# A change to a kernel

A Trainium2 kernel in raw Bass. Each change is traced through the code before it is run; then its result is given, and at the end why.

## The inputs

From the reference program:

~~~python
kernel_name = 'mk_xattn_seq_d4_seqx_r2_4c1af9'
~~~

The reference program's inputs, by name, type and shape:

~~~text
x: float32 [8, 512, 512]
ctx_2048: float32 [8, 512, 1024]
mask_S_fk1: float32 [512]
mask_S_fk0: float32 [512]
L0_xattn_Wq: float32 [512, 1024]
L0_xattn_Wk: float32 [1024, 1024]
L0_xattn_Wv: float32 [1024, 1024]
L0_xattn_Wo: float32 [1024, 512]
L0_xattn_bo: float32 [512]
L0_xattn_token_indices_A: int32 [2]
L0_xattn_token_indices_B: int32 [2]
L1_xattn_wq: float32 [512, 512]
L1_xattn_wk: float32 [1024, 128]
L1_xattn_wv: float32 [1024, 128]
L1_xattn_wo: float32 [512, 512]
L1_xattn_norm_w: float32 [512]
L2_xattn_wq: float32 [512, 512]
L2_xattn_wk: float32 [1024, 128]
L2_xattn_wv: float32 [1024, 128]
L2_xattn_wo: float32 [512, 512]
L2_xattn_norm_w: float32 [512]
L3_xattn_wq: float32 [512, 512]
L3_xattn_wk: float32 [1024, 128]
L3_xattn_wv: float32 [1024, 128]
L3_xattn_wo: float32 [512, 512]
L3_xattn_norm_w: float32 [512]
~~~

## The kernel

This version passes the check below. Parts that the changes do not touch are left out, as marked.

~~~python
from contextlib import ExitStack, contextmanager
import concourse.bass as bass
from concourse import mybir
P = 128
W = 512
F32 = mybir.dt.float32
F32R = mybir.dt.float32r
I32 = mybir.dt.int32
ALU = mybir.AluOpType
ACT = mybir.ActivationFunctionType
AX = mybir.AxisListType
B = 8
C = 512
CT = 1024
S = 512
INNER0 = 1024
INNER = 512
KV = 128
LAYERS = 3
PROJ = INNER0 + LAYERS * KV
KT = S // P
# ... lines 22 to 30 left out
def project_contexts(nc, ctx_t, wk, wv, k_scratch, v_scratch, first, bias, bias_rows):
# ... lines 32 to 36 left out
    VB = KT * VP
# ... lines 38 to 41 left out
    START = [("c", 0), ("w", 0), *(("c", j) for j in range(1, NCH)), *(("w", n) for n in range(1, 5))]
    EARLY = 5
    LAST_RAW = RAW - 1
    BANKS = 4
    V_BANK = 2 * KB % BANKS
    with ExitStack() as mem:
        def sb(n, shape, dt):
            return mem.enter_context(nc.sbuf_tensor(f"{name}_{n}", shape, dt))
        def sem(n):
            return mem.enter_context(nc.semaphore(f"{name}_{n}"))
# ... lines 52 to 69 left out
        ps = mem.enter_context(nc.psum_tensor(f"{name}_ps", [P, BANKS, W], F32))
# ... lines 71 to 93 left out
        def start_place(kind, i):
            at = START.index((kind, i))
            return at % RAW, at // RAW + 1
# ... lines 97 to 108 left out
        def width(n):
            return W if n // KT < 2 else LAYERS * KV
# ... lines 111 to 126 left out
        def _(sp):
# ... lines 128 to 135 left out
            for at, (kind, i) in enumerate(START):
                if at >= RAW:
                    before, j = START[at - RAW]
# ... lines 139 to 161 left out
            def values(bb, last):
                for par in range(2):
                    b = bb * 2 + par
                    for n in range(VB):
                        w = width(n)
                        sp.wait_ge(v_taken, b * VB + n + 1)
                        sp.dma_start(v_scratch[b, n % KT][:, n // KT * W:n // KT * W + w],
# ... lines 169 to 194 left out
        def _(act):
# ... lines 196 to 208 left out
            def keys(bb, last):
                for par in range(2):
                    b = bb * 2 + par
                    for n in range(KB):
# ... lines 213 to 215 left out
                        act.activation(out[m % 2][:, 0, :], ps[:, m % BANKS, :], ACT.Copy).then_inc(k_hi, 1)
# ... lines 217 to 221 left out
            def values(bb, last):
                for par in range(2):
                    b = bb * 2 + par
                    for n in range(VB):
# ... lines 226 to 228 left out
                        act.activation(as_f32(out[n % 2][:, 0, 0:w]), ps[:, v_bank(n), 0:w], ACT.Copy).then_inc(v_taken, 1)
# ... lines 230 to 243 left out
        def _(dve):
# ... lines 245 to 259 left out
            def keys(bb, last):
                for par in range(2):
                    b = bb * 2 + par
                    for n in range(KB):
                        m = par * KB + n
                        dve.wait_ge(k_hi, b * KB + n + 1)
                        dve.tensor_tensor(out[m % 2][:, 1, :], ps[:, m % BANKS, :], as_f32(out[m % 2][:, 0, :]),
# ... lines 267 to 315 left out
        def _(pe):
            def behind(taken, at, distance):
                if not isinstance(at, int) or at >= distance:
                    pe.wait_ge(taken, at - distance + 1)
            def keys(bb, last):
                for par in range(2):
                    b = bb * 2 + par
                    for n in range(KB):
                        m = par * KB + n
                        behind(k_taken, b * KB + n, 2 if m < 2 else BANKS)
                        for k in range(KC):
# ... lines 327 to 330 left out
                            for i, (w, c) in enumerate(((w_hi, c_hi), (w_hi, c_lo), (w_lo, c_hi))):
                                done = pe.matmul(ps[:, m % BANKS, :], w[:, k, n * P:(n + 1) * P], c[par][:, k, :],
                                                 start=(k == 0 and i == 0), stop=(k == KC - 1 and i == 2))
                        done.then_inc(k_done, 1)
            def values(bb, last):
                for par in range(2):
                    b = bb * 2 + par
                    for n in range(VB):
                        w, t, c0 = width(n), n % KT, n // KT * W
# ... lines 340 to 345 left out
                        for k in range(KC):
                            if n == 0 and k % 2 == 0:
                                pe.wait_ge(c_split, (B + b) * NCH + k // 2 + 1)
                            for i, (c, v) in enumerate(((c_hi, w_hi), (c_hi, w_lo), (c_lo, w_hi))):
                                done = pe.matmul(ps[:, v_bank(n), 0:w], c[par][:, k, t * P:(t + 1) * P],
# ... lines 351 to 355 left out
class Kind:
    def __init__(self, layers, inner, head, shared_kv):
        self.layers = layers
        self.d = head
        self.T = inner // P
        self.H = P // head
        self.shared = shared_kv
        self.PASS = 4 * head // P
        self.NS = self.H // 2 * KT
        self.M = self.H * QT
        self.KHEADS = 1 if shared_kv else self.H
        assert self.M == 2 * self.NS and self.T % RING == 0
RING = 4
AHEAD = 3
def attention_layers(nc, name, kind, x_in, x_out, k_scratch, v_scratch, wq, wo, shared, norm_w=None,
                     bias=None):
    L, d, T, H, NS, M, PASS = kind.layers, kind.d, kind.T, kind.H, kind.NS, kind.M, kind.PASS
    N = L * B
# ... lines 374 to 376 left out
    PRE = (KT - 1, KT - 1) if has_norm else (KT,)
# ... lines 378 to 381 left out
    LEAD = M + (12 if has_norm else 2)
    PLACES = (10, 10, M, M, 12) if has_norm else (M,) * T + (0,)
    FIRST = [sum(PLACES[:t]) for t in range(T + 1)]
    PERIOD = T * M
# ... lines 386 to 395 left out
    with ExitStack() as mem:
        def sb(n, shape, dt):
            return mem.enter_context(nc.sbuf_tensor(f"{name}_{n}", shape, dt))
        def sem(n):
            return mem.enter_context(nc.semaphore(f"{name}_{n}"))
# ... lines 401 to 410 left out
        q_ops = sb("q_ops", [P, RING, H, PASS, S], F32R)
        k_ops = sb("k_ops", [P, RING, kind.KHEADS, PASS, S], F32R)
        v = sb("v", [P, KT, P], F32)
        probs = sb("probs", [P, NS, 2, S], F32)
# ... lines 415 to 431 left out
        ps = mem.enter_context(nc.psum_tensor(f"{name}_ps", [P, 8, W], F32))
# ... lines 433 to 458 left out
        q_taken = sem("q_taken")
# ... lines 460 to 465 left out
        reduced = sem("reduced")
        turned = sem("turned")
        shifted = sem("shifted")
        scored = sem("scored")
        exped = sem("exped")
# ... lines 471 to 483 left out
        def bank(i):
            return ps[:, i, :]
        def q_bank(t, early):
            return bank((QB, TURNB, OUTB)[t] if early else QB)
        def max_bank(p):
            return MAXB[p % PERIOD]
        def last_use(b, p):
            return max(m for m in range(p - PERIOD, p) if max_bank(m) == b)
        def max_count(it, p):
            return it * PERIOD + LEAD + p + 1
        def max_place(it, p):
            u, n = divmod(LEAD + p, M)
# ... lines 496 to 514 left out
        def _(sp):
            def load_k(it, t, n=None):
                s = t % RING
                b, l = (0, 0) if n is None else (n % B, n // B)
                for i, part in enumerate((0, 1, 0)):
                    at = (i * d) % P
                    dst = as_f32(k_ops[at:at + d, s, :, (i * d) // P, :])
# ... lines 522 to 527 left out
            def load_q(it, t):
                s = t % RING
                sp.wait_ge(q_lo, it * T + t + 1)
                for h in range(H):
                    for i, part in enumerate((qn_lo, qn_hi, qn_hi)):
                        at = (i * d) % P
                        sp.dma_start(as_f32(q_ops[at:at + d, s, h, (i * d) // P, :]),
# ... lines 535 to 548 left out
            else:
# ... lines 550 to 554 left out
                q_rows = as_f32(q_ops[:, :, :, PASS - 1, :]).rearrange("p s h n -> p (s h) n")
                k_rows = as_f32(k_ops[:, :, :, PASS - 1, :]).rearrange("p s h n -> p (s h) n")
# ... lines 557 to 579 left out
            for it in range(N):
                nxt = (it + 1) % N
                for t in range(T):
                    sp.wait_ge(scored, 1 + (it * T + t) * NS)
                    it_q, t_q = place(it, t + AHEAD)
                    load_k(it_q, t_q, it if t + AHEAD < T else nxt)
                    if t == LOAD_AT:
# ... lines 587 to 593 left out
                        else:
                            with sp.If(it < N - 1):
# ... lines 596 to 622 left out
                    if not kind.shared:
                        sp.wait_ge(pv, 1 + (it * T + t + 1) * KT)
# ... lines 625 to 627 left out
                if kind.shared:
                    sp.wait_ge(pv, 1 + (it + 1) * (T * KT))
# ... lines 630 to 639 left out
            for i in range(RES):
                sp.wait_ge(stored[i], 1 + N * UR * DMA)
            sp.wait_ge(x_in_s, (N + 1 + EARLIER) * DMA)
# ... lines 643 to 645 left out
            for t in range(AHEAD):
                sp.wait_ge(k_in[t], ring_count(N, t) * (3 * DMA))
                sp.wait_ge(q_in[t], ring_count(N, t) * (3 * H * DMA))
            sp.wait_ge(v_in, (N + 1 if kind.shared else N * T + 1) * DMA)
        @block.gpsimd
        def _(pool):
            for credit in (scored, pv, normed, den_taken, out_taken, *stored):
# ... lines 653 to 663 left out
            if not has_norm:
                pool.wait_ge(consts, 2)
                pool.memset(as_f32(k_ops[X0:SHIFT, :, :, PASS - 1, :]), 0.0).then_inc(consts, 1)
                pool.wait_ge(consts, 3)
                pool.memset(as_f32(k_ops[SHIFT:P, :, :, PASS - 1, :]), 1.0).then_inc(consts, 1)
# ... lines 669 to 672 left out
            def sum_probs(it, t):
                for i in range(1, max(PRE)):
                    for hp in (hp for hp in range(H // 2) if i < PRE[hp]):
                        n = i * (H // 2) + hp
                        if i > 1:
                            pool.wait_ge(summed, (it * T + t) * SUMS + n - H + 1)
                        pool.wait_ge(exped, (it * T + t) * NS + n + 1)
                        pool.tensor_tensor(sums[:, hp], (probs if i == 1 else sums)[:, hp], probs[:, n], ALU.add)\
# ... lines 681 to 697 left out
            for it in range(N):
# ... lines 699 to 718 left out
        def _(act):
# ... lines 720 to 739 left out
            def round_q(it, t, first=False, early=False):
                if has_norm:
                    act.wait_ge(q_taken, it * T + t + 1)
# ... lines 743 to 751 left out
            def shift(it, t):
                act.wait_ge(turned, it * T + t + 1)
                for h in range(H):
                    ins = act.activation(q_ops[SHIFT:SHIFT + 1, t % RING, h, PASS - 1, :],
                                         ps[32 * h:32 * h + 1, TURNB, :], ACT.Copy)
                ins.then_inc(shifted, 1)
            def take_denominators(it, t):
# ... lines 759 to 763 left out
                act.activation(stage[:, t % 2, :], bank(DENB), ACT.Copy).then_inc(den_taken, 1)
            def take_outputs(it, t):
                act.wait_ge(pv, 1 + (it * T + t + 1) * KT)
                act.wait_ge(normed, 1 + it * T + t)
                act.activation(out_raw[:, :], bank(OUTB), ACT.Copy).then_inc(out_taken, 1)
# ... lines 769 to 780 left out
            for it in range(N):
                for t in range(T):
                    for s in range(NS):
                        act.wait_ge(scored, 1 + (it * T + t) * NS + s + 1)
                        act.activation(probs[:, s], ps[:, 2 * (s % 2):2 * (s % 2) + 2, :], ACT.Exp)\
                            .then_inc(exped, 1)
                        if t == SPLIT_AT and s in ((3,) if has_norm else (0, 2)):
                            round_x(it + 1, 0 if has_norm else s // 2)
                        if has_norm and t == T - 1 and s == NS - 1:
                            squares(it + 2)
                        if has_norm and t == 1 and s == NS - 1:
                            act.wait_ge(q_taken, (it + 1) * T)
# ... lines 793 to 795 left out
                        if has_norm and t > 0 and s == NS // 2:
# ... lines 797 to 799 left out
                        if not has_norm and t in WO_AT and s == NS // 2:
                            with act.If(it == 0):
                                round_chunk(HALF + WO_AT.index(t), 0, WO_AT.index(t) + 1)
                        if has_norm and t == 0 and s == NS // 2:
                            with act.If(it % B == 0):
                                round_chunk(1, 0, 2 * (it // B) + 2)
                        if has_norm and t == SPLIT_AT and s == NS // 2:
# ... lines 807 to 822 left out
        def _(dve):
            dve.memset(max_cols[:, :, :], 0.0).then_inc(consts_v, 1)
            dve.memset(ones[:, :], 1.0).then_inc(consts_v, 1)
            dve.memset(as_f32(q_ops[X0:P, :, :, PASS - 1, :]), 0.0).then_inc(consts_v, 1)
            if has_norm:
                dve.memset(as_f32(k_ops[SHIFT:P, :, :, PASS - 1, :]), 1.0).then_inc(consts_v, 1)
# ... lines 829 to 839 left out
            def mean_square(n):
                dve.wait_ge(ssum_done, n + 1)
                dve.tensor_scalar(ms[:, 0, :], bank(SUMB), 1.0 / C, EPS, ALU.mult, ALU.add).then_inc(ms_step, 1)
# ... lines 843 to 847 left out
            def take_q(it, t, first=False, early=False):
                if has_norm:
# ... lines 850 to 853 left out
                    dve.tensor_tensor(qf[:, :], q_bank(t, early), inv[:, :], ALU.mult).then_inc(q_taken, 1)
# ... lines 855 to 858 left out
            def reduce_max(it, p):
                it_m, t, n = max_place(it, p)
                dve.wait_ge(smax, max_count(it, p))
                col = n % QT + 32 * (n // QT)
                dve.tensor_reduce(max_cols[:, t % 2, col:col + 1], bank(max_bank(p)),
                                  AX.X, ALU.max, negate=True).then_inc(reduced, 1)
# ... lines 865 to 876 left out
            def normalise(it, t):
                dve.wait_ge(recip_done, (it * T + t + 1) * PARTS)
                dve.tensor_tensor(stage[:, t % 2, :], bank(OUTB), stage[:, t % 2, :], ALU.mult).then_inc(normed, 1)
# ... lines 880 to 888 left out
            def add_result(it, o):
# ... lines 890 to 892 left out
                if has_norm:
                    ins = dve.tensor_tensor(results[:, o % RES, :], bank(OB[o]), x_res[:, o % RS, :], ALU.add)
                else:
                    ins = dve.scalar_tensor_tensor(out=results[:, o % RES, :], in0=bank(OB[o]),
# ... lines 897 to 899 left out
            def grouped_tile(it, t):
                p, main = FIRST[t], (8, 10, M, M)[t]
                for i in range(main):
                    reduce_max(it, p + i)
# ... lines 904 to 916 left out
                if t == 0:
                    reduce_max(it, p + main)
                reciprocals(it, t, range(2, 3))
                if t == 0:
                    reduce_max(it, p + main + 1)
                take_q(*place(it, t + AHEAD))
                reciprocals(it, t, range(3, PARTS))
            def head_tile(it, t):
                p = FIRST[t]
                for i in range(M - 2):
                    reduce_max(it, p + i)
                    if t in WO_AT and i == M // 2:
# ... lines 929 to 935 left out
                reduce_max(it, p + M - 2)
                reduce_max(it, p + M - 1)
                take_q(*place(it, t + AHEAD))
            for p in range(-LEAD, 0):
                reduce_max(0, p)
            for it in range(N):
# ... lines 942 to 952 left out
                if has_norm:
                    for i in range(5):
                        reduce_max(it, FIRST[T] + i)
                    add_result(it, 0)
                    reduce_max(it, FIRST[T] + 5)
                    add_result(it, 1)
                    for i in range(6, 9):
                        reduce_max(it, FIRST[T] + i)
                    add_result(it, 2)
                    for i in range(9, 12):
                        reduce_max(it, FIRST[T] + i)
# ... lines 964 to 968 left out
        def _(pe):
            bank_q = q_taken if has_norm else q_lo
            def sum_squares(n, parts=1):
                pe.wait_ge(sq_step, (n + 1) * SQ)
                for k in range(parts):
                    last = pe.matmul(bank(SUMB), ones[:, :], sq[:, k, :], start=(k == 0), stop=(k == parts - 1))
# ... lines 975 to 987 left out
            def maxima(it, p):
# ... lines 989 to 995 left out
                if last_use(max_bank(p), p) >= -LEAD:
                    pe.wait_ge(reduced, max_count(it, last_use(max_bank(p), p)))
                pe.matmul(bank(max_bank(p)), q_ops[0:SHIFT, s, h, PASS - 1, q * P:(q + 1) * P],
                          k_ops[0:SHIFT, s, k_head(h), PASS - 1, :], start=True, stop=True).then_inc(smax, 1)
            def turn(it, t):
                pe.wait_ge(reduced, (it * T + t + 1) * M)
                for q in range(QT):
                    last = pe.transpose(ps[:, TURNB, q * P:(q + 1) * P], max_cols[:, t % 2, q:q + P], ident[:, :])
                last.then_inc(turned, 1)
            def scores(it, t, n):
                s, kt, hp = t % RING, n // (H // 2), n % (H // 2)
# ... lines 1007 to 1012 left out
                if n >= 2:
                    pe.wait_ge(exped, (it * T + t) * NS + n - 1)
                for j in range(2):
                    h = 2 * hp + j
                    for p in range(PASS):
                        last = pe.matmul(bank(2 * (n % 2) + j), k_ops[:, s, k_head(h), p, kt * P:(kt + 1) * P],
                                         q_ops[:, s, h, p, :], start=(p == 0), stop=(p == PASS - 1))
                last.then_inc(scored, 1)
            def outputs(it, t, kt):
                if kt == 0:
                    if kind.shared:
                        if t == 0:
                            pe.wait_ge(v_in, (it + 1) * DMA)
                    else:
                        pe.wait_ge(v_in, (it * T + t + 1) * DMA)
                    pe.wait_ge(normed if has_norm else out_taken, 1 + it * T + t)
                pe.wait_ge(exped, (it * T + t) * NS + (kt + 1) * (H // 2))
                for h in range(H):
                    c0 = (t if kind.shared else h) * d
                    last = pe.matmul(ps[h * d:(h + 1) * d, OUTB, :], v[:, kt, c0:c0 + d],
                                     probs[:, kt * (H // 2) + h // 2, h % 2, :],
                                     start=(kt == 0), stop=(kt == KT - 1), skip_group_check=True)
                last.then_inc(pv, 1)
            def denominators(it, t):
                late = range(PRE[0], KT)
                for kt in late:
                    for h in range(H):
                        pe.matmul(ps[h * d:(h + 1) * d, DENB, :], ones[:, 0:d],
                                  probs[:, kt * (H // 2) + h // 2, h % 2, :], start=(kt == late[0]), stop=False,
                                  skip_group_check=True)
                pe.wait_ge(summed, (it * T + t + 1) * SUMS)
                for h in range(H):
                    last = pe.matmul(ps[h * d:(h + 1) * d, DENB, :], ones[:, 0:d], sums[:, h // 2, h % 2, :],
                                     start=(len(late) == 0), stop=True, skip_group_check=True)
                last.then_inc(den_done, 1)
            def project_out(it, o, tiles):
# ... lines 1049 to 1052 left out
                for t in tiles:
                    for i, (w, a) in enumerate(((wo_hi, a_hi), (wo_hi, a_lo), (wo_lo, a_hi))):
                        last = pe.matmul(bank(OB[o]), w[:, t, o * P:(o + 1) * P], a[:, t, :],
# ... lines 1056 to 1072 left out
            for p in range(-LEAD, 0):
                maxima(0, p)
                if p == M - 1 - LEAD:
                    turn(0, 0)
            def free_q(it, t):
                p = FIRST[t + 1] - (2 if not has_norm or t == 0 else 0)
                pe.wait_ge(reduced, max_count(it, last_use(QB, p)))
            def light_tile(it, t):
# ... lines 1081 to 1090 left out
                outputs(it, t, 0)
# ... lines 1092 to 1094 left out
                outputs(it, t, 1)
# ... lines 1096 to 1098 left out
                outputs(it, t, 2)
# ... lines 1100 to 1102 left out
                outputs(it, t, 3)
# ... lines 1104 to 1112 left out
            def full_tile(it, t):
# ... lines 1114 to 1125 left out
                outputs(it, t, 0)
# ... lines 1127 to 1129 left out
                outputs(it, t, 1)
# ... lines 1131 to 1136 left out
                outputs(it, t, 2)
                maxima(it, p + 12)
                maxima(it, p + 13)
                outputs(it, t, 3)
# ... lines 1141 to 1146 left out
            def head_tile(it, t):
                p = FIRST[t]
                for n in range(NS):
                    scores(it, t, n)
                    maxima(it, p + n)
                for i in range(NS, M - 2):
                    maxima(it, p + i)
                for kt in range(KT):
                    outputs(it, t, kt)
# ... lines 1156 to 1159 left out
                maxima(it, p + M - 2)
                project_q(*place(it, t + AHEAD), tiles=range(2, CK))
                maxima(it, p + M - 1)
            for it in range(N):
# ... lines 1164 to 1201 left out
                    pe.wait_ge(o_lo, (it + 1) * T)
                    for o in range(CK - 1):
                        project_out(it, o, range(T - 2, T))
                    project_out(it, CK - 1, range(T))
def grouped_layers(nc, name, x_out, k_scratch, v_scratch, wq, wo, shared, norm_w):
    L, d, T, H, NS, M = LAYERS, 32, INNER // P, 4, 8, 16
    N, G = L * B, L * B * T
    scale = d ** -0.5
    LATE = KT - 1
    SUMS = (LATE - 1) * (H // 2)
    PARTS = 4
    SQ, MS = CK, 1 + PARTS
    LEAD = M + 6
# ... lines 1215 to 1221 stand in the diff
        def sem(n):
            return mem.enter_context(nc.semaphore(f"{name}_{n}"))
        wq_hi, wq_lo = (w[:, :, 0:T * P] for w in shared["wq"])
        x_hi, x_lo = shared["x"]
        x_raw = shared["x_raw"]
        wo_hi, wo_lo = (w[:, :, T * P:T * P + C] for w in shared["wq"])
        w_raw = sb("w_raw", [P, CK, T * P], F32)
        nw = sb("nw", [P, CK], F32)
        sq = sb("sq", [P, CK, S], F32)
        ms = sb("ms", [P, 2, S], F32)
        inv = sb("inv", [P, S], F32)
        qf = sb("qf", [P, S], F32)
        qn_hi = sb("qn_hi", [P, S], F32R)
        qn_lo = sb("qn_lo", [P, S], F32R)
        q_ops = sb("q_ops", [P, RING, H, S], F32R)
        k_ops = sb("k_ops", [P, RING, S], F32R)
        v = sb("v", [P, 2, KT, P], F32)
        probs = sb("probs", [P, NS, 2, S], F32)
# ... lines 1240 to 1249 left out
        ps = mem.enter_context(nc.psum_tensor(f"{name}_ps", [P, 8, W], F32))
# ... lines 1251 to 1264 left out
        q_taken = sem("q_taken")
# ... lines 1266 to 1271 left out
        reduced = sem("reduced")
        turned = sem("turned")
        shifted = sem("shifted")
        scored = sem("scored")
        exped = sem("exped")
# ... lines 1277 to 1285 left out
        o_proj = sem("o_proj")
        res_in = [sem(f"res_in{i}") for i in range(2)]
        added = sem("added")
        stored = [sem(f"stored{i}") for i in range(2)]
        def bank(i):
            return ps[:, i, :]
        def at(it, t):
            return it + t // T, t % T
        def tile_no(it, t):
            return it * T + t
        def there(it, t):
            return not isinstance(it, int) or 0 <= it * T + t < G
        def q_bank(it, t):
# ... lines 1299 to 1306 stand in the diff
            return it * T + t - LAG, it + (t - LAG) // T, (t - LAG) % T
        def ring_uses(it):
            return it + 1
        def wait(engine, semaphore, value):
            if not isinstance(value, int) or value > 0:
                engine.wait_ge(semaphore, value)
        def pairs(engine, batch):
            for it in range(N):
                batch(it, it % 2)
        def where(engine, it, par, r, work):
            if isinstance(it, int):
                if it % B == r:
                    work()
# ... lines 1320 to 1324 left out
        def _(sp):
            def load_k(it, t):
                s = t % RING
                for i, part in enumerate((0, 1, 0)):
                    sp.dma_start(as_f32(k_ops[i * d:(i + 1) * d, s, :]),
                                 k_scratch[it % B, INNER0 // P + it // B, part][t * d:(t + 1) * d, :])\
                        .then_inc(k_in[s], DMA)
            def load_q(it, t):
                s = t % RING
                sp.wait_ge(q_lo, tile_no(it, t) + 1)
                for h in range(H):
                    for i, part in enumerate((qn_lo, qn_hi, qn_hi)):
                        sp.dma_start(as_f32(q_ops[i * d:(i + 1) * d, s, h, :]),
# ... lines 1338 to 1348 left out
            def load_residual(it, t):
                n, b, o = out_block(it, t)
                wait(sp, added, n - 1)
                sp.dma_start(x_res[:, (t + 1) % 2, :], x_out[b % B][o * P:(o + 1) * P, :])\
                    .then_inc(res_in[(t + 1) % 2], DMA)
            def store(it, t):
                n, b, o = out_block(it, t)
                sp.wait_ge(added, n + 1)
                sp.dma_start(x_out[b % B][o * P:(o + 1) * P, :], results[:, (t + 1) % 2, :])\
                    .then_inc(stored[(t + 1) % 2], DMA)
            def batch(it, par):
                def next_wq():
                    sp.wait_ge(w_split, 2 * ((it + 2) // B))
                    load_wq((it + 2) // B)
                def this_wo():
                    sp.wait_ge(w_split, 2 * (it // B) + 1)
                    load_wo(it // B)
                for t in range(T):
                    if there(it, t + AHEAD):
                        wait(sp, scored, tile_no(it, t) * NS)
                        load_k(*at(it, t + AHEAD))
                    if there(it, t - LAG):
                        load_residual(it, t)
                    if there(it, t - LAG - 1):
                        store(it, t - 1)
                    if t == 1 and there(it, 2 * T):
                        sp.wait_ge(x_split, (it + 2) * CK)
                        load_x(it + 2)
                    if t == 1 and there(it, T):
                        wait(sp, pv, it * T * KT)
                        load_v(it + 1, 1 - par)
                    if t == 2:
                        where(sp, it, par, 0, this_wo)
                    if t == 3 and there(it, 2 * T):
                        where(sp, it, par, B - 2, next_wq)
                    if there(it, t + AHEAD):
                        load_q(*at(it, t + AHEAD))
                    if isinstance(it, int) and it == N - 1 and t == 0:
                        sp.wait_ge(x_split, N * CK)
                        load_x(N - 1)
# ... lines 1389 to 1397 left out
            load_residual(N, 0)
            store(N - 1, T - 1)
            store(N, 0)
            for o in range(CK):
                sp.wait_ge(added, G - CK + o + 1)
                sp.dma_start(x_out[B - 1][o * P:(o + 1) * P, :], sq[:, o, :]).then_inc(stored[0], DMA)
            sp.wait_ge(stored[0], ((G - CK) // 2 + CK) * DMA)
            sp.wait_ge(stored[1], (G - CK) // 2 * DMA)
        @block.gpsimd
        def _(pool):
            pool.sem_inc(x_in, DMA)
            pool.sem_inc(x_rounded, 2)
            pool.sem_inc(x_split, CK)
            pool.sem_inc(sq_step, SQ - 1)
            pool.memset(ident[:, :], 0.0).then_inc(consts, 1)
            pool.wait_ge(consts, 1)
            pool.affine_select(out=ident[:, :], in_=ident[:, :], compare_op=ALU.not_equal, fill=1.0, base=0,
                               pattern=[[-1, P]], channel_multiplier=1).then_inc(consts, 1)
            def sum_squares(n):
                for k in range(1, CK):
                    pool.wait_ge(sq_step, n * SQ + k)
                    pool.tensor_tensor(sq[:, 0, :], sq[:, 0, :], sq[:, k, :], ALU.add).then_inc(sq_step, 1)
            def sum_probs(it, t, n):
# ... lines 1421 to 1427 stand in the diff
                pool.wait_ge(q_hi, tile_no(it, t) + 1)
                pool.tensor_tensor(qn_lo[:, :], qf[:, :], as_f32(qn_hi[:, :]), ALU.subtract).then_inc(q_lo, 1)
            def normalise(it, t):
                g = tile_no(it, t)
                pool.wait_ge(recip_done, (g + 1) * PARTS)
                pool.wait_ge(out_taken, g + 1)
                pool.tensor_tensor(stage[:, t % 2, :], out_raw[:, :], stage[:, t % 2, :], ALU.mult).then_inc(normed, 1)
            def rest_output(it, t, par):
                pool.wait_ge(o_hi, tile_no(it, t) + 1)
                pool.tensor_tensor(a_lo[:, par, t, :], stage[:, t % 2, :], as_f32(a_hi[:, par, t, :]), ALU.subtract)\
                    .then_inc(o_lo, 1)
            def batch(it, par):
                for t in range(T):
                    if there(it, t - 2):
                        rest_output(*at(it, t - 2), par if t >= 2 else 1 - par)
# ... lines 1443 to 1448 left out
                    if there(it, t + AHEAD):
                        rest_q(*at(it, t + AHEAD))
                    sum_probs(it, t, 4)
                    sum_probs(it, t, 5)
                    if there(it, t - 1):
                        normalise(*at(it, t - 1))
# ... lines 1455 to 1457 left out
            rest_output(N - 1, T - 2, 1)
            normalise(N - 1, T - 1)
            rest_output(N - 1, T - 1, 1)
        @block.scalar
        def _(act):
# ... lines 1463 to 1482 left out
                act.activation(inv[:, :], ms[:, 1, :], ACT.Sqrt, scale=scale * scale).then_inc(inv_done, 1)
            def round_q(it, t):
                g = tile_no(it, t)
                act.wait_ge(q_taken, g + 1)
                it_p, t_p = at(it, t - 1)
                if there(it_p, t_p):
                    act.wait_ge(q_in[t_p % RING], ring_uses(it_p) * (3 * H * DMA))
                act.activation(qn_hi[:, :], qf[:, :], ACT.Copy).then_inc(q_hi, 1)
            def shift(it, t, half):
                act.wait_ge(turned, tile_no(it, t) + 1)
                for h in range(2 * half, 2 * half + 2):
                    last = act.activation(q_ops[SHIFT:SHIFT + 1, t % RING, h, :],
                                          ps[32 * h:32 * h + 1, turn_bank(it, t), :], ACT.Copy)
# ... lines 1496 to 1505 stand in the diff
                wait(act, normed, g)
                act.activation(out_raw[:, :], bank(OUTB), ACT.Copy).then_inc(out_taken, 1)
            def take_denominators(it, t):
                g = tile_no(it, t)
                act.wait_ge(den_done, g + 1)
                wait(act, o_lo, g - 1)
                act.activation(stage[:, t % 2, :], bank(FB), ACT.Copy).then_inc(den_taken, 1)
            def round_output(it, t, par):
                act.wait_ge(normed, tile_no(it, t) + 1)
                act.activation(a_hi[:, par, t, :], stage[:, t % 2, :], ACT.Copy).then_inc(o_hi, 1)
            def batch(it, par):
                for t in range(T):
                    exponential(it, t, 0)
                    if there(it, t - 2):
                        round_output(*at(it, t - 2), par if t >= 2 else 1 - par)
                    if there(it, t - 1):
                        take_outputs(*at(it, t - 1))
                        take_denominators(*at(it, t - 1))
# ... lines 1524 to 1528 left out
                    if t == 1 and there(it, T):
                        act.wait_ge(q_taken, (it + 1) * T)
# ... lines 1531 to 1533 left out
                    if there(it, t + AHEAD):
                        round_q(*at(it, t + AHEAD))
# ... lines 1536 to 1545 left out
                    if there(it, t + 1):
                        shift(*at(it, t + 1), 0)
                    exponential(it, t, 7)
                    if there(it, t + 1):
                        shift(*at(it, t + 1), 1)
# ... lines 1551 to 1558 left out
            round_output(N - 1, T - 2, 1)
            take_outputs(N - 1, T - 1)
            take_denominators(N - 1, T - 1)
            round_output(N - 1, T - 1, 1)
        @block.vector
        def _(dve):
            dve.memset(max_cols[:, :, :], 0.0).then_inc(consts_v, 1)
            dve.memset(ones[:, :], 1.0).then_inc(consts_v, 1)
            dve.memset(as_f32(q_ops[SHIFT:P, :, :, :]), 0.0).then_inc(consts_v, 1)
            dve.memset(as_f32(k_ops[SHIFT:P, :, :]), 1.0).then_inc(consts_v, 1)
# ... lines 1569 to 1579 left out
            def mean_square(n, from_bank):
                dve.wait_ge(ssum_done, n + 1)
                dve.tensor_scalar(ms[:, 0, :], bank(from_bank), 1.0 / C, EPS, ALU.mult, ALU.add).then_inc(ms_step, 1)
# ... lines 1583 to 1585 left out
                    dve.wait_ge(ms_step, MS * n + 1)
                dve.reciprocal(ms[:, 1, i * w:(i + 1) * w], ms[:, 0, i * w:(i + 1) * w]).then_inc(ms_step, 1)
            def take_q(it, t):
                g = tile_no(it, t)
                dve.wait_ge(q_proj, g + 1)
                wait(dve, q_lo, g)
                dve.wait_ge(inv_done, it + 1)
                dve.tensor_tensor(qf[:, :], q_bank(it, t), inv[:, :], ALU.mult).then_inc(q_taken, 1)
            def reduce_max(no, t, n, b):
                dve.wait_ge(smax, no + 1)
                col = n % QT + 32 * (n // QT)
                dve.tensor_reduce(max_cols[:, t % 2, col:col + 1], bank(b), AX.X, ALU.max, negate=True)\
                    .then_inc(reduced, 1)
# ... lines 1599 to 1605 stand in the diff
                    .then_inc(x_split, 1)
            def reciprocal(it, t, i):
                if there(it, t):
                    n = S // PARTS
                    if i == 0:
                        dve.wait_ge(den_taken, tile_no(it, t) + 1)
                    part = stage[:, t % 2, i * n:(i + 1) * n]
                    dve.reciprocal(part, part).then_inc(recip_done, 1)
            def add_result(it, t):
                n, b, o = out_block(it, t)
                i = (t + 1) % 2
                uses = it * (T // 2) + (t - LAG) // 2
                dve.wait_ge(o_proj, n + 1)
                dve.wait_ge(res_in[i], (uses + 1) * DMA)
                wait(dve, stored[i], uses * DMA)
                dve.tensor_tensor(results[:, i, :], bank(FB if there(it, t) else 0), x_res[:, i, :], ALU.add)\
                    .then_inc(added, 1)
            def batch(it, par):
                first = isinstance(it, int) and it == 0
                for t in range(T):
# ... lines 1626 to 1636 left out
                    reciprocal(*at(it, t - 1), 0)
                    maximum(it, t, 3)
                    maximum(it, t, 4)
                    reciprocal(*at(it, t - 1), 1)
                    maximum(it, t, 5)
                    if there(it, t + AHEAD):
                        take_q(*at(it, t + AHEAD))
# ... lines 1644 to 1650 left out
                    reciprocal(*at(it, t - 1), 2)
# ... lines 1652 to 1656 left out
                    reciprocal(*at(it, t - 1), 3)
# ... lines 1658 to 1681 left out
            for no in range(LEAD):
                reduce_max(no, no // M, no % M, max_bank(no))
            pairs(dve, batch)
            for i in range(PARTS):
                reciprocal(N - 1, T - 1, i)
            add_result(N, 0)
            dve.wait_ge(x_in, (N + 1) * DMA)
            for o in range(CK):
                dve.wait_ge(o_proj, G - CK + o + 1)
                dve.tensor_tensor(sq[:, o, :], bank(1 + o), x_raw[:, o, :], ALU.add).then_inc(added, 1)
        @block.tensor
        def _(pe):
            def sum_squares(n, b, parts=1):
                pe.wait_ge(sq_step, (n + 1) * SQ)
                for k in range(parts):
                    last = pe.matmul(bank(b), ones[:, :], sq[:, k, :], start=(k == 0), stop=(k == parts - 1))
                last.then_inc(ssum_done, 1)
            def project_q(it, t, tiles=range(CK)):
                if not there(it, t):
                    return
                if 0 in tiles:
                    wait(pe, den_taken, tile_no(it, t) - AHEAD)
# ... lines 1704 to 1708 left out
                    for i, (w, x) in enumerate(((wq_hi, x_hi), (wq_hi, x_lo), (wq_lo, x_hi))):
                        last = pe.matmul(q_bank(it, t), w[:, k, t * P:(t + 1) * P], x[:, k, :],
                                         start=(k == 0 and i == 0), stop=(k == CK - 1 and i == 2))
                if CK - 1 in tiles:
                    last.then_inc(q_proj, 1)
            def one_maximum(it, t, n, b):
                s, h, q = t % RING, n // QT, n % QT
                if n == 0:
                    pe.wait_ge(k_in[s], ring_uses(it) * (3 * DMA))
                    pe.wait_ge(q_in[s], ring_uses(it) * (3 * H * DMA))
                pe.matmul(bank(b), q_ops[0:SHIFT, s, h, q * P:(q + 1) * P], k_ops[0:SHIFT, s, :],
                          start=True, stop=True).then_inc(smax, 1)
            def maximum(it, t, i):
# ... lines 1722 to 1729 stand in the diff
                g = tile_no(it, t)
                pe.wait_ge(reduced, (g + 1) * M)
                if there(it, t - LAG - 1):
                    pe.wait_ge(added, g - LAG)
                else:
                    pe.wait_ge(q_taken, g + AHEAD)
                    pe.wait_ge(ms_step, 2 * MS if t > 0 else 2 * MS + 1)
                for q in range(QT):
                    last = pe.transpose(ps[:, FB, q * P:(q + 1) * P], max_cols[:, t % 2, q:q + P], ident[:, :])
                last.then_inc(turned, 1)
            def scores(it, t, n):
# ... lines 1741 to 1751 stand in the diff
                g = tile_no(it, t)
                if kt == 0:
# ... lines 1754 to 1760 stand in the diff
                                     start=(kt == 0), stop=(kt == KT - 1), skip_group_check=True)
                last.then_inc(pv, 1)
            def denominators(it, t):
                if not there(it, t):
                    return
                g = tile_no(it, t)
                if there(it, t + 1):
                    pe.wait_ge(shifted, 2 * (g + 2))
                else:
                    pe.wait_ge(added, g - LAG + 1)
                for h in range(H):
                    pe.matmul(ps[h * d:(h + 1) * d, FB, :], ones[:, 0:d],
                              probs[:, LATE * (H // 2) + h // 2, h % 2, :], start=True, stop=False,
                              skip_group_check=True)
                pe.wait_ge(summed, (g + 1) * SUMS)
                for h in range(H):
                    last = pe.matmul(ps[h * d:(h + 1) * d, FB, :], ones[:, 0:d], sums[:, h // 2, h % 2, :],
                                     start=False, stop=True, skip_group_check=True)
                last.then_inc(den_done, 1)
            def out_part(o, par, tiles, b):
                for t in tiles:
                    for i, (w, a) in enumerate(((wo_hi, a_hi), (wo_hi, a_lo), (wo_lo, a_hi))):
                        last = pe.matmul(bank(b), w[:, t, o * P:(o + 1) * P], a[:, par, t, :],
# ... lines 1784 to 1786 left out
            def project_out(it, t, par, tile):
                if not there(it, t - LAG):
                    return
                n, b, o = out_block(it, t)
                if tile == 0:
                    wait(pe, den_taken, tile_no(it, t))
                    if there(it, t + AHEAD):
                        pe.wait_ge(q_taken, tile_no(it, t) + AHEAD + 1)
                    if t == T - 1 and there(it, 2 * T):
                        pe.wait_ge(ms_step, MS * (it + 2) + 1)
                    if o == 0:
                        pe.wait_ge(w_split, 2 * (b // B) + 2)
                        pe.wait_ge(o_lo, (b + 1) * T)
                out_part(o, par if t == 0 else 1 - par, [tile], FB)
            def batch(it, par):
# ... lines 1802 to 1807 stand in the diff
                    scores(it, t, 1)
                    maximum(it, t, 2)
                    project_q(*at(it, t + AHEAD), range(1))
                    maximum(it, t, 3)
                    project_q(*at(it, t + AHEAD), range(1, 2))
                    scores(it, t, 2)
                    maximum(it, t, 4)
                    project_q(*at(it, t + AHEAD), range(2, 3))
                    maximum(it, t, 5)
# ... lines 1817 to 1823 stand in the diff
                    if t == T - 1 and there(it, 2 * T):
                        pe.wait_ge(q_taken, tile_no(it, t) + AHEAD + 1)
                        sum_squares(it + 2, FB)
                    maximum(it, t, 7)
                    scores(it, t, 4)
                    maximum(it, t, 8)
                    project_out(it, t, par, 0)
                    maximum(it, t, 9)
                    project_out(it, t, par, 1)
                    scores(it, t, 5)
                    maximum(it, t, 10)
# ... lines 1835 to 1840 stand in the diff
                    scores(it, t, 6)
# ... lines 1842 to 1848 stand in the diff
            sum_squares(0, OUTB, CK)
# ... lines 1850 to 1867 stand in the diff
            pe.wait_ge(o_lo, G - 1)
            for o in range(CK):
                out_part(o, 1, [2], 1 + o)
            pe.wait_ge(o_lo, G)
            for o in range(CK):
                out_part(o, 1, [3], 1 + o)
def build(nc, a, out):
    k_scratch = nc.dram_tensor("k_scratch", (B, PROJ // P, 2, P, S), F32, kind="Internal").ap()
    bias_rows = nc.dram_tensor("bias_rows", (6, S), F32, kind="Internal").ap()
    v_scratch = nc.dram_tensor("v_scratch", (B, KT, P, PROJ), F32, kind="Internal").ap()
    bias = dict(bo=a["bo"], rows=bias_rows, mask_a=a["mask_a"], mask_b=a["mask_b"], tok_a=a["tok_a"], tok_b=a["tok_b"])
    with ExitStack() as mem:
        def halves(n, shape):
            return [mem.enter_context(nc.sbuf_tensor(f"{n}_{part}", shape, F32R)) for part in ("hi", "lo")]
# ... lines 1882 to 1920 left out
~~~

## The check

Each version is built for the chip and then run in the instruction-level simulator with its race detector on. The run must end, and the outputs must be finite and agree with the reference within bounds. A version can fail by a data race, a semaphore race, a deadlock, NaN or inf, wrong values, a read of memory that it has not written, or a refusal by the build. The simulator fills memory that was never written with NaN and refuses most reads of bytes that still belong to an earlier tile.

## Change 1, to the kernel above

~~~diff
--- before.py
+++ after.py
@@ -1215,7 +1215,8 @@
     LAG = T + 1
     OUTB, FB = 6, 7
     FIRST_QB = (FB, 0, 2)
-    FIRST_TURNB = 3
+    FIRST_TURNB = 2
+    SCORE_BANKS = MAX_BANKS = 3
     with ExitStack() as mem:
         def sb(n, shape, dt):
             return mem.enter_context(nc.sbuf_tensor(f"{name}_{n}", shape, dt))
@@ -1299,8 +1300,10 @@
             return bank(FIRST_QB[t] if isinstance(it, int) and it == 0 and t < AHEAD else FB)
         def turn_bank(it, t):
             return FIRST_TURNB if isinstance(it, int) and it == 0 and t == 0 else FB
+        def score_bank(g, n, j):
+            return (2 * (g * NS + n) + j) % SCORE_BANKS
         def max_bank(i):
-            return 4 + i % 2
+            return SCORE_BANKS + i % MAX_BANKS
         def max_target(it, t, i):
             return t + (LEAD + i) // M, (LEAD + i) % M
         def out_block(it, t):
@@ -1421,7 +1424,7 @@
                 g, hp = tile_no(it, t), n % (H // 2)
                 if n >= H:
                     pool.wait_ge(summed, g * SUMS + n - H + 1)
-                pool.wait_ge(exped, g * NS + n + 1)
+                pool.wait_ge(exped, 2 * (g * NS + n + 1))
                 pool.tensor_tensor(sums[:, hp], (probs if n < H else sums)[:, hp], probs[:, n], ALU.add)\
                     .then_inc(summed, 1)
             def rest_q(it, t):
@@ -1496,10 +1499,11 @@
                 last.then_inc(shifted, 1)
             def exponential(it, t, n):
                 g = tile_no(it, t)
-                act.wait_ge(scored, g * NS + n + 1)
                 if n < 2:
                     wait(act, summed, (g - 1) * SUMS + n + 1)
-                act.activation(probs[:, n], ps[:, 2 * (n % 2):2 * (n % 2) + 2, :], ACT.Exp).then_inc(exped, 1)
+                for j in range(2):
+                    act.wait_ge(scored, 2 * (g * NS + n) + j + 1)
+                    act.activation(probs[:, n, j, :], bank(score_bank(g, n, j)), ACT.Exp).then_inc(exped, 1)
             def take_outputs(it, t):
                 g = tile_no(it, t)
                 act.wait_ge(pv, (g + 1) * KT)
@@ -1599,7 +1603,7 @@
             def maximum(it, t, i):
                 t_m, n = max_target(it, t, i)
                 if there(it, t_m):
-                    reduce_max(tile_no(it, t) * M + LEAD + i, t_m, n, max_bank(i))
+                    reduce_max(tile_no(it, t) * M + LEAD + i, t_m, n, max_bank(tile_no(it, t) * M + LEAD + i))
             def split_x(n, k):
                 dve.wait_ge(x_rounded, 2 * n + k // 2 + 1)
                 dve.tensor_tensor(x_lo[:, k, :], x_raw[:, k, :], as_f32(x_hi[:, k, :]), ALU.subtract)\
@@ -1722,8 +1726,8 @@
                 t_m, n = max_target(it, t, i)
                 if there(it, t_m):
                     no = tile_no(it, t) * M + LEAD + i
-                    pe.wait_ge(reduced, no - 1)
-                    one_maximum(*at(it, t_m), n, max_bank(i))
+                    pe.wait_ge(reduced, no - MAX_BANKS + 1)
+                    one_maximum(*at(it, t_m), n, max_bank(no))
             def turn(it, t):
                 if not there(it, t):
                     return
@@ -1741,11 +1745,10 @@
                 g, s, kt, hp = tile_no(it, t), t % RING, n // (H // 2), n % (H // 2)
                 if n < 2:
                     pe.wait_ge(shifted, 2 * g + 1 + n)
-                wait(pe, exped, g * NS + n - 1)
                 for j in range(2):
-                    last = pe.matmul(bank(2 * (n % 2) + j), k_ops[:, s, kt * P:(kt + 1) * P], q_ops[:, s, 2 * hp + j, :],
-                                     start=True, stop=True)
-                last.then_inc(scored, 1)
+                    wait(pe, exped, 2 * (g * NS + n) + j + 1 - SCORE_BANKS)
+                    pe.matmul(bank(score_bank(g, n, j)), k_ops[:, s, kt * P:(kt + 1) * P], q_ops[:, s, 2 * hp + j, :],
+                              start=True, stop=True).then_inc(scored, 1)
             def outputs(it, t, kt, par):
                 if not there(it, t):
                     return
@@ -1754,7 +1757,7 @@
                     if t == 0:
                         pe.wait_ge(v_in, (it + 1) * DMA)
                     wait(pe, out_taken, g)
-                pe.wait_ge(exped, g * NS + (kt + 1) * (H // 2))
+                pe.wait_ge(exped, 2 * (g * NS + (kt + 1) * (H // 2)))
                 for h in range(H):
                     last = pe.matmul(ps[h * d:(h + 1) * d, OUTB, :], v[:, par, kt, t * d:(t + 1) * d],
                                      probs[:, kt * (H // 2) + h // 2, h % 2, :],
@@ -1802,6 +1805,7 @@
                 for t in range(T):
                     scores(it, t, 0)
                     maximum(it, t, 0)
+                    outputs(*at(it, t - 1), KT - 2, par if t > 0 else 1 - par)
                     outputs(*at(it, t - 1), KT - 1, par if t > 0 else 1 - par)
                     denominators(*at(it, t - 1))
                     maximum(it, t, 1)
@@ -1817,7 +1821,6 @@
                     project_q(*at(it, t + AHEAD), range(3, 4))
                     scores(it, t, 3)
                     maximum(it, t, 6)
-                    outputs(it, t, 0, par)
                     if isinstance(it, int) and it == 0 and t == 0:
                         pe.wait_ge(q_taken, AHEAD + 1)
                         sum_squares(1, FB)
@@ -1835,6 +1838,7 @@
                     project_out(it, t, par, 2)
                     project_out(it, t, par, 3)
                     maximum(it, t, 11)
+                    outputs(it, t, 0, par)
                     outputs(it, t, 1, par)
                     turn(*at(it, t + 1))
                     maximum(it, t, 12)
@@ -1842,7 +1846,6 @@
                     maximum(it, t, 13)
                     scores(it, t, 7)
                     maximum(it, t, 14)
-                    outputs(it, t, 2, par)
                     maximum(it, t, 15)
             pe.wait_ge(consts, 2)
             pe.wait_ge(consts_v, 4)
@@ -1850,18 +1853,20 @@
             for t in range(AHEAD):
                 project_q(0, t)
             for no in range(LEAD):
-                wait(pe, reduced, no - 1)
+                wait(pe, reduced, no - MAX_BANKS + 1)
                 one_maximum(0, no // M, no % M, max_bank(no))
                 if no == M + 1:
                     pe.wait_ge(reduced, M)
+                    pe.wait_ge(q_taken, AHEAD)
                     for q in range(QT):
                         last = pe.transpose(ps[:, FIRST_TURNB, q * P:(q + 1) * P], max_cols[:, 0, q:q + P], ident[:, :])
                     last.then_inc(turned, 1)
             pe.wait_ge(q_taken, AHEAD)
             pairs(pe, batch)
+            outputs(N - 1, T - 1, KT - 2, 1)
             outputs(N - 1, T - 1, KT - 1, 1)
             denominators(N - 1, T - 1)
-            pe.wait_ge(exped, G * NS)
+            pe.wait_ge(exped, 2 * G * NS)
             out_part(T - 1, 0, range(T), 0)
             for o in range(CK):
                 out_part(o, 1, range(2), 1 + o)
~~~

### Trace

1. Hunks in order, no judgement.
- Constants: `FIRST_TURNB` 3 to 2; new `SCORE_BANKS = MAX_BANKS = 3`.
- `score_bank(g, n, j)` rotates banks 0 to 2; `max_bank` rotates banks 3 to 5.
- Pool `sum_probs`: `exped` target doubled.
- ACT `exponential`: two one-bank activations, each with its own `scored` wait and its own `exped` increment.
- DVE `maximum`: bank from the global number.
- PE `maximum`: `reduced` wait at distance 3.
- PE `scores`: one `exped` wait and one `scored` increment per matmul.
- PE `outputs`: `exped` target doubled.
- PE `batch`: outputs 2 moves into the next tile, outputs 0 moves later.
- PE start and tail: `no - MAX_BANKS + 1`, an extra `q_taken` wait, outputs KT-2 added, `2 * G * NS`.

2. Score bank reuse. Let m = 2*(g*NS+n)+j. The matmul waits for `exped` >= m+1-3 = m-2. The bank's earlier user was m-3, whose activation makes `exped` equal m-2. For m=2 the value is 0 and `wait` emits nothing, which is right for a first use. For m=3 (bank 0) it waits for 1. For m=16 (tile 1, n=0, bank 1) it waits for 14, the activation of m=13, also bank 1. ACT waits for `scored` >= m+1, the completion of matmul m. The ring is closed on both sides.

3. Max banks. Number `no` uses bank 3+no%3 and waits for `reduced` >= no-2, the reduction of no-3. At no=3 the wait is 1; at no=22 (it=0, t=0, i=0, LEAD=22) it is 20. DVE computes the same bank from the same number. Closed by `pe.wait_ge(reduced, no - MAX_BANKS + 1)`.

4. Does bank 2 collide at the start? It holds q of tile 2 (`FIRST_QB[2]`), then the first transposes, then score m=2. The new `pe.wait_ge(q_taken, AHEAD)` places the transposes after DVE's reading of q. Score m=2 belongs to n=1 and waits for `shifted` >= 2, so both shift halves have read bank 2. Banks 0 and 1 are written earlier, at n=0, while ACT may still read bank 2; those are other banks. Bank 0 held q of tile 1, also taken by then. Clean.

5. Moved outputs. Does exponential(t, n) overwrite `probs` that a later output still reads? ACT's write of probs 0 in tile t waits for scores(t,0), which PE issues after outputs(t-1,0) and outputs(t-1,1). Probs 4 to 7 are read by outputs(t-1,2), outputs(t-1,3) and the denominators, all ahead of scores(t,1) in PE's stream. The Trainium skill's TensorE page says matmuls start and complete in program order, so the `scored` wait covers those reads. OUTB: outputs(t,0) waits for `out_taken` g, and ACT's `take_outputs` waits for pv g*4, reached by PE after scores(t,0). No cycle appears there.

6. Tail. Bank 0 is written after `exped` reaches 2*G*NS, so every score bank has been read. Banks 1 to 4 include max banks 3 and 4; the last `turn` waited for `reduced` = G*M, so those have been read too. Fine.

7. `scored` and `exped` now count two per n instead of one. Which waits on them were updated? `exped`: `sum_probs`, `outputs`, `scores` and the tail are. `scored`: ACT's wait is. The printed code has one more `scored` wait, on the sync queue in `batch`, and no hunk touches it:
`wait(sp, scored, tile_no(it, t) * NS)` followed by `load_k(*at(it, t + AHEAD))`.
With RING=4 and AHEAD=3, tile g+3 goes to slot (g+3)%4, which is the slot of tile g-1. Formerly `scored` = 8g meant all eight n of tiles 0 to g-1 were finished. Now those tiles produce 16g increments, and 8g comes at half of them.

8. By hand for it=0, t=1 (g=1). The wait is `scored` >= 8. Tile 0's scores n=0,1,2,3 give 2 each, so 8 arrives after scores(0,3). Then `load_k(1, 0)` runs three DMAs into `k_ops[i * d:(i + 1) * d, 0, :]`, all 512 columns of partitions 0 to 95. Scores(0,4) to scores(0,7) still read `k_ops[:, s, kt * P:(kt + 1) * P]` with s=0 and kt=2,3, columns 256 to 511. Formerly the wait for 8 came after n=7.

9. Could another wait hold the sync queue until scores(0,7) finish? Before this load the queue issues load_q of tile 3, with `sp.wait_ge(q_lo, tile_no(it, t) + 1)`, value 4. That `q_lo` comes from Pool's `rest_q`, after ACT's `round_q`, DVE's `take_q` and PE's project_q(3), whose last part `range(3, 4)` is issued before scores(0,3). Nothing in that chain needs scores(0,4) to scores(0,7). At it=0, t=0 `load_residual` and `store` are absent, since `there(0, -5)` is false. DMA source and slot semaphores (`k_in`) order only readers after the load. Nothing printed orders the write after the four remaining score pairs.

10. A middle trip: g=16 waits for 128, while tiles 0 to 15 produce 256. So `scored` holds nothing back there. The previous load_q requires `q_lo` of tile 18, whose projection ends before scores(15,3); scores(15,4) to scores(15,7) still read slot 15%4 = 3, which load_k(19) overwrites. The same gap is open in every later tile. The last, g = G-4 for load_k(G-1), is alike.

11. load_q for the same slot is behind this weak wait as well. It waits for `q_lo` of tile g+3, whose projection in tile g is issued after scores(g,2), so PE order covers tile g-1's reads of `q_ops`. That closes; only `k_ops` is exposed.

12. Weighing. Bank rotation, exponentials and moved outputs close. The finding is the stale sync-queue target: scored increments doubled, its threshold did not, so a DMA write of `k_ops` slot 0 is unordered with PE reads of scores(0,4) to scores(0,7). It arises first at tile 1 and recurs in every tile. Wrong scores could follow, but the race detector should meet the unordered pair first. The left-out sync lines could not add a wait inside the printed loop body. The forecast is a data race on `k_ops`.

Verdict before the run: it fails with a data race (chance of passing: 3 in 100).

### Result

The version failed with a data race.

~~~text
RaceCondition: Single-core race (core 0)
WRITE(a1_k_ops) without proper synchronization with prior op READ(a1_k_ops) which is PE instruction #8535, but this WRITE is only synchronized with PE instructions through #8526. The current op is SDMA packets on HWDGE queue of SP (qSPDynamicHW) engines 0,1,2,3,4,5,6,7,8,9,10,11,12,13,14,15 (#1093 on engine 0).
Prior Instruction I-30857 :  PE Matmult wait:S[a1_exped]>=9 out=[dt.float32@a1_ps_set+1024:[[4096, 128], [1, 512]]] in=[dt.float32r@a1_q_ops_set+1536:[[8192, 128], [1, 512]], dt.float32r@a1_k_ops_set+256:[[2048, 128], [1, 128]]] start_tensor_calc=True stop_tensor_calc=True tile_size=(128, 128) tile_position=(0, 0)  update:S[a1_scored]++1
Current Instruction I-17041 :  SP DMACopy wait:S[a1_scored]>=8 out=[dt.float32@a1_k_ops_set:[[2048, 32], [1, 512]]] in=[dt.float32@k_scratch_set+2490368:[[512, 32], [1, 512]]] queue=qSPDynamicHW mode=Copy oob_is_err=True cce_op=AluOpType.bypass single_packet=False ant_dge_precooked=True  update:S[a1_k_in0]+=16
~~~

## Trying a fix

Steps 7 and 8 found it. The DMA with `a1_scored` >= 8 and `a1_k_in0` is `load_k(1, 0)`; the matmul with `a1_exped` >= 9 is m=11, scores(0,5) with j=1, reading slot 0 from column 256. The sync queue's target must double.

~~~diff
--- before.py
+++ after.py
@@ -1369,5 +1369,5 @@
                 for t in range(T):
                     if there(it, t + AHEAD):
-                        wait(sp, scored, tile_no(it, t) * NS)
+                        wait(sp, scored, 2 * tile_no(it, t) * NS)
                         load_k(*at(it, t + AHEAD))
                     if there(it, t - LAG):
~~~

At tile g the load now waits for 16g, reached only by the second matmul of scores(g-1,7), so every score read of the reused slot precedes the DMA. That is the point the old count marked. A deadlock is unlikely: the maxima in tile g-1 need keys up to tile g+1, loaded at tile g-2. The remaining risk is an un-doubled wait in left-out lines, or a second fault in the moved outputs or new banks; the printed code shows neither. Chance of passing: 91 in 100.

The patched version passed the check.

The run confirms the doubled target under the check; the patched version was not run on a chip. It cures the fault: 16g comes with the second matmul of scores(g-1,7), the slot's last score read, so no more order is added than the buffer needs. Nothing of the change is given up; the load may overlap less of tile g-1 than in the failing version. No printed line shows another stale `scored` or `exped` target.

## Why change 1 failed

The rule is in the code: a wait target must count increments as the producer now makes them. Before the change each n gave one increment after both its matmuls, so `tile_no(it, t) * NS` named the end of the previous tile, and that alone kept `load_k` off the slot. Matmuls complete in program order by the Trainium skill's TensorE page, so one count at the tile's last matmul covers every earlier read.

On a chip (not run) the new K could land under the remaining scores: the skill's overview says engines synchronize only through semaphores.

The trace in hindsight. The forecast of a data race on `k_ops` was right. Steps 7 and 8 decided it.

Step 12 is false in "recurs in every tile": `load_k` runs only where `there(it, t + AHEAD)` holds, so the last such load is at g = G-4, as step 10 says. Its "could not add a wait inside the printed loop body" holds up to `load_k(1, 0)`, but in later tiles the loop calls `load_x`, `load_v`, `load_wq` and `load_wo`, whose bodies are left out.

Step 9's "Nothing in that chain needs scores(0,4) to scores(0,7)" rested partly on left-out ACT and Pool lines. The failing run settles it: the write was synchronized only through PE #8526, before the read at #8535.

To carry over. When a change alters how often a semaphore is incremented, find every wait on it on every queue, buffer-reuse waits before DMA loads included, and check that each target is still reached only after the event it must follow, or that other order covers that event.
